# A change to a kernel

A Trainium2 kernel in Tile for eight cores. Each change is traced through the code before it is run; then its result is given, and at the end why.

## The inputs

From the reference program:

~~~python
kernel_name = 'mk_flamingo_gated_d1_seqx_r4_84fd6c'
~~~

The reference program's inputs, by name, type and shape, before any split over the cores:

~~~text
x: bfloat16 [4, 1024, 256]
ctx_768: bfloat16 [4, 77, 192]
g_xattn: bfloat16 [1]
g_ffn: bfloat16 [1]
L0_xattn_ln1_g: bfloat16 [256]
L0_xattn_ln1_b: bfloat16 [256]
L0_xattn_ln2_g: bfloat16 [192]
L0_xattn_ln2_b: bfloat16 [192]
L0_xattn_Wq: bfloat16 [256, 256]
L0_xattn_bq: bfloat16 [256]
L0_xattn_Wk: bfloat16 [192, 256]
L0_xattn_bk: bfloat16 [256]
L0_xattn_Wv: bfloat16 [192, 256]
L0_xattn_bv: bfloat16 [256]
L0_xattn_Wo: bfloat16 [256, 256]
L0_xattn_bo: bfloat16 [256]
L0_ffn_gate_w: bfloat16 [256, 8]
L0_ffn_gate_b: bfloat16 [8]
L0_ffn_w1: bfloat16 [8, 256, 1024]
L0_ffn_b1: bfloat16 [8, 1024]
L0_ffn_w2: bfloat16 [8, 1024, 256]
L0_ffn_b2: bfloat16 [8, 256]
~~~

## The kernel

This version passes the check below.

~~~python
from concourse import bass, mybir
F32 = mybir.dt.float32
BF = mybir.dt.bfloat16
F16 = mybir.dt.float16
I32 = mybir.dt.int32
U32 = mybir.dt.uint32
AF = mybir.ActivationFunctionType
ALU = mybir.AluOpType
AX = mybir.AxisListType
ET = mybir.EngineType
EPS = 1e-5
def input_shard_spec():
    return {
        "x": (("core_a", "core_b"), "hbm", None),
        "ctx_768": (("core_a", "core_b"), None, None),
    }
def kernel(tc, ins, outs):
    nc = tc.nc
    V, S, T, G = nc.vector, nc.scalar, nc.tensor, nc.gpsimd
    out = outs[0]
    ins = {k: v[tuple(slice(None) for _ in v.shape)] for k, v in ins.items()}
    with (
        tc.sbuf_pool(name="const", bufs=1) as cp,
        tc.sbuf_pool(name="work", bufs=2) as wp,
        tc.psum_pool(name="ps", bufs=1) as pp,
        tc.manual_schedule(),
    ):
        def st(shape, dt=BF, name="t"):
            return cp.tile(shape, dt, name=name)
        def pm(shape, dt=F32, tag="m", bufs=2, name="pm"):
            return pp.tile(shape, dt, name=name, tag=tag, bufs=bufs)
        S.preload_act_table_set("natural_log_exp_and_others")
        xa = "L0_xattn_"
        ca = st([128, 8], BF, "ca")
        cb = st([128, 8], BF, "cb")
        gg = st([128, 2], BF, "gg")
        V.memset(ca[:], 0.0)
        def colload(eng, t, i, key, p=128):
            eng.dma_start(out=t[:p, i:i + 2], in_=ins[key].rearrange("(k p) -> p k", p=p))
        def wload(key, p, name):
            w = st([p, 2, 256], BF, name)
            nc.sync.dma_start(out=w[:], in_=ins[xa + key].rearrange("(k p) e -> p k e", p=p))
            return w
        w1, w2 = [None] * 8, [None] * 8
        def load_w1(e):
            w1[e] = st([128, 2, 1024], BF, f"w1_{e}")
            nc.sync.dma_start(out=w1[e][:], in_=ins["L0_ffn_w1"][e].rearrange("(k p) h -> p k h", p=128))
        def load_w2(e):
            w2[e] = st([128, 8, 256], BF, f"w2_{e}")
            nc.sync.dma_start(out=w2[e][:], in_=ins["L0_ffn_w2"][e].rearrange("(c p) d -> p c d", p=128))
        ctx = st([77, 192], BF, "ctx")
        nc.sync.dma_start(out=ctx[:], in_=ins["ctx_768"][0])
        x_sb = [st([128, 2, 256], BF, f"x{h}") for h in range(2)]
        xv = ins["x"][0].rearrange("(h p j) d -> h p j d", h=2, j=2)
        nc.sync.dma_start(out=x_sb[0][:], in_=xv[0])
        colload(nc.sync, ca, 0, xa + "ln2_g", 96)
        wk = wload("Wk", 96, "wk")
        wq = wload("Wq", 128, "wq")
        colload(nc.sync, cb, 0, xa + "ln1_g")
        wv = wload("Wv", 96, "wv")
        wo = wload("Wo", 128, "wo")
        colload(nc.sync, cb, 6, xa + "bo")
        bo = st([1, 256], BF, "bo")
        nc.sync.dma_start(out=bo[:], in_=ins[xa + "bo"].unsqueeze(0))
        gw = st([128, 2, 8], BF, "gw")
        nc.sync.dma_start(out=gw[:], in_=ins["L0_ffn_gate_w"].rearrange("(k p) e -> p k e", p=128))
        load_w1(0)
        nc.sync.dma_start(out=x_sb[1][:], in_=xv[1])
        b1r = st([64, 128], BF, "b1r")
        nc.sync.dma_start(out=b1r[:], in_=ins["L0_ffn_b1"].rearrange("e (c f) -> (e c) f", f=128))
        gbb = st([128, 8], BF, "gbb")
        nc.sync.dma_start(out=gbb[:], in_=ins["L0_ffn_gate_b"].unsqueeze(0).broadcast_to([128, 8]))
        load_w2(0)
        b2 = st([8, 256], BF, "b2")
        nc.sync.dma_start(out=b2[:], in_=ins["L0_ffn_b2"])
        for e in range(1, 8):
            load_w1(e)
            load_w2(e)
        colload(G, ca, 2, xa + "ln2_b", 96)
        io1 = st([128, 256], F16, "io1")
        G.iota(io1[:], pattern=[[1, 256]], base=1, channel_multiplier=0, allow_small_or_imprecise_dtypes=True)
        iop = st([128, 1], F32, "iop")
        G.iota(iop[:], pattern=[[0, 1]], base=1, channel_multiplier=1, allow_small_or_imprecise_dtypes=True)
        colload(G, ca, 4, xa + "bk")
        colload(G, cb, 2, xa + "ln1_b")
        colload(G, cb, 4, xa + "bq")
        colload(G, ca, 6, xa + "bv")
        G.dma_start(out=gg[:, 0:1], in_=ins["g_xattn"].unsqueeze(0).broadcast_to([128, 1]))
        G.dma_start(out=gg[:, 1:2], in_=ins["g_ffn"].unsqueeze(0).broadcast_to([128, 1]))
        io8 = st([128, 2, 2, 8], F32, "io8")
        G.iota(io8[:], pattern=[[0, 2], [0, 2], [1, 8]], base=0, channel_multiplier=0, allow_small_or_imprecise_dtypes=True)
        ones = st([128, 128], BF, "ones")
        V.memset(ones[:], 1.0)
        o256 = st([128, 128], BF, "o256")
        V.memset(o256[:], 1.0 / 256)
        ybank = [pp.tile([128, 2, 2, 128], F32, name=f"yb{i}") for i in range(2)]
        for yb in ybank:
            V.memset(yb[:], 0.0)
        ident = st([128, 128], BF, "ident")
        U = st([128, 128], BF, "U")
        AG = [st([128, 88], BF, f"AG{k}") for k in range(2)]
        VOG = st([77, 264], BF, "VOG")
        tg = st([128, 2], F32, "tg")
        kT = [st([128, 88], BF, f"kT{k}") for k in range(2)]
        vT = [st([128, 77], BF, f"vT{k}") for k in range(2)]
        for k in range(2):
            V.memset(kT[k][:], 0.0)
        bqp = st([128, 2], BF, "bqp")
        eps = st([128, 2], F32, "eps")
        V.memset(eps[:, 0:1], EPS)
        V.memset(eps[:, 1:2], EPS * EPS)
        def rstd(dst, var):
            S.activation(dst, var, AF.Ln, bias=eps[:dst.shape[0], 0:1])
            S.activation(dst, dst, AF.Exp, scale=-0.5)
        H = [dict() for _ in range(2)]
        def attn(h):
            d = H[h]
            def t(shape, dt, name):
                return st(shape, dt, f"{name}{h}")
            x = x_sb[h]
            mv = t([128, 2, 2], F32, "mvx")
            bb = [t([128, 6], F32, f"bb{j}_") for j in range(2)]
            V.bn_stats(out=bb[0][:], in_=x[:, 0, :])
            yield
            V.bn_stats(out=bb[1][:], in_=x[:, 1, :])
            for j in range(2):
                V.bn_aggr(out=mv[:, j, :], in_=bb[j][:])
            vv = t([128, 2], F32, "vv")
            rs = t([128, 2], F32, "rsx")
            S.activation(vv[:], mv[:, :, 1], AF.Ln, bias=eps[:, 1:2], scale=1.0 + EPS)
            S.activation(rs[:], vv[:], AF.Exp, scale=-0.5)
            sd = t([128, 2], F32, "sdx")
            S.activation(sd[:], vv[:], AF.Exp, scale=0.5)
            yield
            z = t([128, 2, 256], BF, "z")
            for j in range(2):
                V.tensor_scalar(out=z[:, j, :], in0=x[:, j, :], scalar1=mv[:, j, 0:1], scalar2=rs[:, j:j + 1], op0=ALU.subtract, op1=ALU.mult)
            yield
            pt = pm([128, 2, 2, 128], BF)
            for j in range(2):
                for k in range(2):
                    T.transpose(pt[:, k, j, :], z[:, j, k * 128:(k + 1) * 128], ident[:])
            yield
            zT = t([128, 2, 2, 128], BF, "zT")
            V.tensor_copy(out=zT[:], in_=pt[:])
            yield
            ps = pm([128, 2, 88], F32)
            for j in range(2):
                for k in range(2):
                    T.matmul(ps[:, j, 0:85], lhsT=zT[:, k, j, :], rhs=AG[k][:, 0:85], start=(k == 0), stop=False)
                for k in range(2):
                    T.matmul(ps[:, j, 0:85], lhsT=bqp[:, k:k + 1].to_broadcast([128, 128]), rhs=kT[k][:, 0:85], start=False, stop=(k == 1))
            yield
            nm = t([128, 2], F32, "nm")
            V.tensor_reduce(out=nm[:], in_=ps[:, :, 0:77], axis=AX.X, op=ALU.min)
            P = t([128, 2, 77], BF, "P")
            sm = t([128, 2], F32, "sm")
            for j in range(2):
                S.activation(P[:, j, :], ps[:, j, 0:77], AF.Exp, bias=nm[:, j:j + 1], scale=-1.0, accum_out=sm[:, j:j + 1])
            yield
            Pn = t([128, 2, 77], BF, "Pn")
            for j in range(2):
                V.reciprocal(out=sm[:, j:j + 1], in_=sm[:, j:j + 1])
                V.tensor_scalar(out=Pn[:, j, :], in0=P[:, j, :], scalar1=sm[:, j:j + 1], scalar2=None, op0=ALU.mult)
            lgz = t([128, 2, 8], F32, "lgz")
            V.tensor_tensor(out=lgz[:], in0=ps[:, :, 77:85], in1=sd[:].unsqueeze(2).to_broadcast([128, 2, 8]), op=ALU.mult)
            yield
            pP = pm([128, 2, 128], BF)
            for j in range(2):
                T.transpose(pP[:77, j, :], Pn[:, j, :], ident[:])
            yield
            PT = t([77, 2, 128], BF, "PT")
            V.tensor_copy(out=PT[:], in_=pP[:77])
            yield
            pos_ = []
            for j in range(2):
                po = pm([128, 264], F32)
                T.matmul(po[:, 0:256], lhsT=ident[:], rhs=x[:, j, :], start=True, stop=False)
                T.matmul(po[:, 0:256], lhsT=PT[:, j, :], rhs=VOG[:, 0:256], start=False, stop=True)
                T.matmul(po[:, 256:264], lhsT=PT[:, j, :], rhs=VOG[:, 256:264], start=True, stop=True)
                pos_.append(po)
            yield
            x2 = t([128, 2, 256], F32, "x2")
            mv2 = t([128, 2, 2], F32, "mv2")
            lg = t([128, 2, 8], F32, "lg")
            bc = [t([128, 6], F32, f"bc{j}_") for j in range(2)]
            for j in range(2):
                V.bn_stats(out=bc[j][:], in_=pos_[j][:, 0:256])
                V.tensor_tensor(out=lg[:, j, :], in0=pos_[j][:, 256:264], in1=lgz[:, j, :], op=ALU.add)
            for j in range(2):
                V.bn_aggr(out=mv2[:, j, :], in_=bc[j][:])
            rs2 = t([128, 2], F32, "rs2")
            rstd(rs2[:], mv2[:, :, 1])
            yield
            nmr = t([128, 2], F32, "nmr")
            xn = t([128, 2, 256], BF, "xn")
            V.scalar_tensor_tensor(out=nmr[:], in0=mv2[:, :, 0], scalar=-1.0, in1=rs2[:], op0=ALU.mult, op1=ALU.mult)
            for j in range(2):
                V.scalar_tensor_tensor(out=lg[:, j, :], in0=lg[:, j, :], scalar=rs2[:, j:j + 1], in1=gbb[:], op0=ALU.mult, op1=ALU.add)
            S.activation(xn[:, 1, :], pos_[1][:, 0:256], AF.Identity, bias=nmr[:, 1:2], scale=rs2[:, 1:2])
            m8 = t([128, 2, 8], F32, "m8")
            ix = t([128, 2, 8], U32, "ix")
            for j in range(2):
                V.max(out=m8[:, j, :], in_=lg[:, j, :])
            for j in range(2):
                V.max_index(out=ix[:, j, :], in_max=m8[:, j, :], in_values=lg[:, j, :])
            yield
            oh = t([128, 2, 2, 8], F32, "oh")
            V.tensor_tensor(out=oh[:], in0=io8[:], in1=ix[:, :, 0:2].unsqueeze(3).to_broadcast([128, 2, 2, 8]), op=ALU.is_equal)
            sel = t([128, 2, 8], BF, "sel")
            V.tensor_tensor(out=sel[:], in0=oh[:, :, 0, :], in1=oh[:, :, 1, :], op=ALU.add)
            V.tensor_scalar(out=xn[:, 0, :], in0=pos_[0][:, 0:256], scalar1=mv2[:, 0, 0:1], scalar2=rs2[:, 0:1], op0=ALU.subtract, op1=ALU.mult)
            S.copy(x2[:, 1, :], pos_[1][:, 0:256])
            S.copy(x2[:, 0, :], pos_[0][:, 0:256])
            yield
            pr = pm([128, 2, 2, 8], F32, *(("xg", 1) if h == 0 else ("m", 2)))
            T.matmul(pr[:, 1], lhsT=ones[:], rhs=sel[:], start=True, stop=True)
            T.matmul(pr[:, 0], lhsT=U[:], rhs=sel[:], start=True, stop=True)
            yield
            row = t([1, 3, 8], I32, "row")
            lr1 = t([128, 2, 8], F32, "lr1")
            ex = t([128, 2, 8], F32, "ex")
            V.memset(ex[:], 0.0)
            cnt = t([1, 8], F32, "cnt")
            V.tensor_scalar(out=cnt[:], in0=pr[0:1, 1, 0, :], scalar1=1.0, scalar2=None, op0=ALU.max)
            V.tensor_tensor(out=lr1[:], in0=pr[:, 0], in1=sel[:], op=ALU.mult)
            V.tensor_tensor(out=row[:, 1, :], in0=cnt[:], in1=pr[0:1, 1, 1, :], op=ALU.max)
            d.update(xn=xn, lr1=lr1, x2=x2)
            sx(h, 0, V)
            yield
            for j in range(2):
                V.tensor_tensor_scan(out=ex[:, j, 1:8], data0=ones[:, 0:7], data1=pr[:, 1, j, 0:7], initial=0.0, op0=ALU.mult, op1=ALU.add)
            V.tensor_scalar(out=row[:, 0:3:2, :], in0=ex[0:1], scalar1=1.0, scalar2=None, op0=ALU.add)
            flat = row[:].rearrange("p a e -> p (a e)")
            why = "token counts of one 128-token tile (clamped to at least 1), and 1 + their running sums"
            def vload(a, b, eng):
                return nc.values_load_multi_w_load_instructions(flat[0:1, a:b], engines=[eng], min_val=1, max_val=257, skip_runtime_bounds_check_because=why)[1]
            npe = vload(8, 16, ET.PE)
            dv = vload(8, 16, ET.DVE)
            ac = vload(0, 24, ET.Activation)
            d.update(npe=npe, nac=ac[8:16], b=(ac[0:8], ac[16:24]), ndv=dv)
            sx(h, 1, V)
            t1 = t([128, 2, 8], F32, "t1")
            V.tensor_tensor(out=t1[:], in0=ex[:], in1=pr[:, 0], op=ALU.add)
            for e in range(2, 8):
                sx(h, e, G)
            d["ysl"] = [t([128, 2, 392], BF, f"ysl{j}_") for j in range(2)]
            yield
            t2 = t([128, 2, 2, 8], F32, "t2")
            V.tensor_tensor(out=t2[:], in0=oh[:], in1=t1[:].unsqueeze(2).to_broadcast([128, 2, 2, 8]), op=ALU.mult)
            ge = t([128, 2, 8], F32, "ge")
            V.tensor_tensor(out=ge[:], in0=m8[:], in1=m8[:, :, 0:1].to_broadcast([128, 2, 8]), op=ALU.subtract)
            S.activation(ge[:], ge[:], AF.Exp)
            pos = t([128, 2, 2], F32, "pos")
            V.tensor_reduce(out=pos[:], in_=t2[:], axis=AX.X, op=ALU.add)
            yield
            gs = t([128, 2], F32, "gs")
            V.tensor_reduce(out=gs[:], in_=ge[:], axis=AX.X, op=ALU.add)
            V.reciprocal(out=gs[:], in_=gs[:])
            V.tensor_scalar(out=gs[:], in0=gs[:], scalar1=tg[:, 1:2], scalar2=None, op0=ALU.mult)
            gt = t([128, 2, 2], F32, "gt")
            V.tensor_tensor(out=gt[:], in0=ge[:, :, 0:2], in1=gs[:].unsqueeze(2).to_broadcast([128, 2, 2]), op=ALU.mult)
            yield
            V.tensor_tensor(out=oh[:], in0=oh[:], in1=gt[:].unsqueeze(3).to_broadcast([128, 2, 2, 8]), op=ALU.mult)
            gm = t([128, 2, 8], BF, "gm")
            V.tensor_tensor(out=gm[:], in0=oh[:, :, 0, :], in1=oh[:, :, 1, :], op=ALU.add)
            d["GT"] = []
            d["gT"] = []
            for j in range(2):
                Gm = t([128, 2, 256], BF, f"Gm{j}_")
                for c in range(2):
                    V.tensor_scalar(out=Gm[:, c, :], in0=io1[:], scalar1=pos[:, j, c:c + 1], scalar2=gt[:, j, c:c + 1], op0=ALU.is_equal, op1=ALU.mult)
                    yield
                pGT = pm([128, 3, 128], F32)
                T.matmul(pGT[:8, 2, :], lhsT=gm[:, j, :], rhs=ident[:], start=True, stop=True)
                for sb in range(2):
                    for c in range(2):
                        T.matmul(pGT[:, sb, :], lhsT=Gm[:, c, sb * 128:(sb + 1) * 128], rhs=ident[:], start=(c == 0), stop=(c == 1))
                yield
                GT = t([128, 2, 128], BF, f"GT{j}_")
                S.copy(GT[:], pGT[:, 0:2, :])
                gT = t([8, 128], BF, f"gT{j}_")
                V.tensor_copy(out=gT[:], in_=pGT[:8, 2, :])
                d["GT"].append(GT)
                d["gT"].append(gT)
                yield
        def sx(h, e, eng):
            Sx = st([128, 2, 128], BF, f"Sx{h}_{e}")
            for j in range(2):
                eng.tensor_scalar(out=Sx[:, j, :], in0=io1[:, 0:128], scalar1=H[h]["lr1"][:, j, e:e + 1], scalar2=None, op0=ALU.is_equal)
            H[h][f"S{e}"] = Sx
        bs = st([77, 6], F32, "bs")
        mvc = st([77, 2], F32, "mvc")
        rsc = st([77, 1], F32, "rsc")
        V.bn_stats(out=bs[:], in_=ctx[:])
        V.bn_aggr(out=mvc[:], in_=bs[:])
        rstd(rsc[:], mvc[:, 1:2])
        V.tensor_scalar(out=ident[:], in0=io1[:, 0:128], scalar1=iop[:, 0:1], scalar2=None, op0=ALU.is_equal)
        genA = attn(0)
        next(genA)
        zc = st([77, 192], BF, "zc")
        V.tensor_scalar(out=zc[:], in0=ctx[:], scalar1=mvc[:, 0:1], scalar2=rsc[:, 0:1], op0=ALU.subtract, op1=ALU.mult)
        pz = [pm([96, 128], BF) for k in range(2)]
        for k in range(2):
            T.transpose(pz[k][:, :77], zc[:, k * 96:(k + 1) * 96], ident[:77, :77])
        pq = pm([128, 2, 256], BF, "xg", 1)
        for ek in range(2):
            for dk in range(2):
                T.transpose(pq[:, ek, dk * 128:(dk + 1) * 128], wq[:, dk, ek * 128:(ek + 1) * 128], ident[:])
        caf = st([128, 8], F32, "caf")
        V.tensor_copy(out=caf[:, 0:4], in_=ca[:, 0:4])
        next(genA)
        x2T = [st([96, 77], BF, f"x2T{k}") for k in range(2)]
        S.activation(x2T[1][:], pz[1][:, :77], AF.Identity, bias=caf[:96, 3:4], scale=caf[:96, 1:2])
        V.tensor_scalar(out=x2T[0][:], in0=pz[0][:, :77], scalar1=caf[:96, 0:1], scalar2=caf[:96, 2:3], op0=ALU.mult, op1=ALU.add)
        def proj(w, tags):
            ps_ = []
            for m in range(2):
                p = pm([128, 77], F32, *tags[m])
                for k in range(2):
                    T.matmul(p[:], lhsT=w[:, k, m * 128:(m + 1) * 128], rhs=x2T[k][:], start=(k == 0), stop=(k == 1))
                ps_.append(p)
            return ps_
        def proj_out(p, dst, bc):
            V.tensor_scalar(out=dst[0][:, 0:77], in0=p[0][:], scalar1=caf[:, bc:bc + 1], scalar2=None, op0=ALU.add)
            S.activation(dst[1][:, 0:77], p[1][:], AF.Identity, bias=caf[:, bc + 1:bc + 2])
        ph_, m_, xg_ = ("ph", 3), ("m", 2), ("xg", 1)
        wqT = st([128, 2, 256], BF, "wqT")
        S.copy(wqT[:], pq[:])
        pk = proj(wk, (ph_, ph_))
        V.tensor_copy(out=caf[:, 4:6], in_=ca[:, 4:6])
        proj_out(pk, kT, 4)
        next(genA)
        cbf = st([128, 8], F32, "cbf")
        V.tensor_copy(out=cbf[:, 0:6], in_=cb[:, 0:6])
        g1n = st([128, 2], F32, "g1n")
        V.tensor_scalar(out=g1n[:], in0=cbf[:, 0:2], scalar1=-1.0 / 16, scalar2=None, op0=ALU.mult)
        pbq = pm([128, 2], F32)
        for m in range(2):
            for k in range(2):
                T.matmul(pbq[:, m:m + 1], lhsT=wq[:, k, m * 128:(m + 1) * 128], rhs=cb[:, 2 + k:3 + k], start=(k == 0), stop=(k == 1))
        pA = [pm([128, 77], F32, *tg_) for tg_ in (ph_, xg_)]
        for dk in range(2):
            for ek in range(2):
                T.matmul(pA[dk][:], lhsT=wqT[:, ek, dk * 128:(dk + 1) * 128], rhs=kT[ek][:, 0:77], start=(ek == 0), stop=(ek == 1))
        next(genA)
        for k in range(2):
            V.tensor_copy(out=AG[k][:, 77:85], in_=gw[:, k, :])
        bqf = st([128, 2], F32, "bqf")
        V.tensor_add(bqf[:], pbq[:], cbf[:, 4:6])
        V.tensor_scalar(out=bqp[:], in0=bqf[:], scalar1=-1.0 / 16, scalar2=None, op0=ALU.mult)
        V.tensor_scalar(out=AG[0][:, 0:77], in0=pA[0][:], scalar1=g1n[:, 0:1], scalar2=None, op0=ALU.mult)
        S.activation(AG[1][:, 0:77], pA[1][:], AF.Copy, scale=g1n[:, 1:2])
        next(genA)
        pv = proj(wv, (ph_, ph_))
        next(genA)
        V.tensor_copy(out=caf[:, 6:8], in_=ca[:, 6:8])
        proj_out(pv, vT, 6)
        S.activation(tg[:], gg[:], AF.Exp, scale=2.0)
        V.tensor_scalar(out=tg[:], in0=tg[:], scalar1=1.0, scalar2=None, op0=ALU.add)
        V.reciprocal(out=tg[:], in_=tg[:])
        V.tensor_scalar(out=tg[:], in0=tg[:], scalar1=-2.0, scalar2=1.0, op0=ALU.mult, op1=ALU.add)
        V.tensor_copy(out=cbf[:, 6:8], in_=cb[:, 6:8])
        next(genA)
        pVT = pm([128, 2, 128], F32, "ph", 3)
        for dk in range(2):
            for ek in range(2):
                T.matmul(pVT[:, dk, :77], lhsT=wo[:, ek, dk * 128:(dk + 1) * 128], rhs=vT[ek][:], start=(ek == 0), stop=(ek == 1))
        pg = pm([128, 8], F32, "xg", 1)
        for k in range(2):
            T.matmul(pg[:], lhsT=o256[:], rhs=gw[:, k, :], start=(k == 0), stop=(k == 1))
        pVO = pm([128, 256], F32, "ph", 3)
        for ek in range(2):
            T.matmul(pVO[:77, :], lhsT=vT[ek][:], rhs=wo[:, ek, :], start=(ek == 0), stop=False)
        T.matmul(pVO[:77, :], lhsT=ones[0:1, :77], rhs=bo[:], start=False, stop=True)
        gwm = st([128, 8], F32, "gwm")
        V.tensor_copy(out=gwm[:], in_=pg[:])
        gwc = st([128, 2, 8], BF, "gwc")
        V.tensor_tensor(out=gwc[:], in0=gw[:], in1=gwm[:].unsqueeze(1).to_broadcast([128, 2, 8]), op=ALU.subtract)
        VOT = st([128, 2, 77], BF, "VOT")
        for dk in range(2):
            V.tensor_scalar(out=VOT[:, dk, :], in0=pVT[:, dk, :77], scalar1=cbf[:, 6 + dk:7 + dk], scalar2=tg[:, 0:1], op0=ALU.add, op1=ALU.mult)
        S.activation(VOG[:, 0:256], pVO[:77, :], AF.Copy, scale=tg[:77, 0:1])
        next(genA)
        pvg = pm([128, 8], F32, "xg", 1)
        for dk in range(2):
            T.matmul(pvg[:77, :], lhsT=VOT[:, dk, :], rhs=gwc[:, dk, :], start=(dk == 0), stop=(dk == 1))
        next(genA)
        V.tensor_copy(out=VOG[:, 256:264], in_=pvg[:77, :])
        next(genA)
        V.tensor_scalar(out=U[:], in0=io1[:, 0:128], scalar1=iop[:, 0:1], scalar2=None, op0=ALU.is_ge)
        pb1 = pm([128, 64], BF, "xg", 1)
        T.transpose(pb1[:], b1r[:], ident[:64, :64])
        b1c = st([128, 64], F32, "b1c")
        S.copy(b1c[:], pb1[:])
        while "ysl" not in H[0]:
            next(genA)
        gens = [attn(1), genA]
        def pump(n=1):
            for _ in range(n):
                while gens:
                    try:
                        next(gens[0])
                        break
                    except StopIteration:
                        gens.pop(0)
        order = [(0, 0), (0, 1), (0, 2), (0, 3), (0, 4), (1, 0), (1, 1), (0, 5), (1, 2), (1, 3), (0, 6), (1, 4), (1, 5), (0, 7), (1, 6), (1, 7)]
        N = len(order)
        state = [dict() for _ in order]
        cr = {}
        for nm_, eng in (("T", T), ("S", S), ("V", V)):
            cr[nm_] = [eng.to_reg(v) for v in (1, 128, 2, 4)]
        def shp(k, n, m):
            one, c128, two, four = cr[k]
            tail = [(one, one), (one, one)]
            if m == 1:
                return [(one, n), (one, one)] + tail
            return [(one, n), (c128, two if m == 2 else four)] + tail
        def shapes(h, e):
            d = H[h]
            if e % 2 == 0:
                T.move_shape([T.shape_register(h * 16 + 2 * e + i) for i in range(4)], [shp("T", d["npe"][e + i // 2], 1 + i % 2) for i in range(4)])
                V.move_shape([V.shape_register(h * 16 + 2 * e + i) for i in range(4)], [shp("V", d["ndv"][e + i // 2], (2, 4)[i % 2]) for i in range(4)])
            if e % 4 == 0:
                S.move_shape([S.shape_register(h * 8 + e + i) for i in range(4)], [shp("S", d["nac"][e + i], 2) for i in range(4)])
        def gather(s):
            h, e = order[s]
            d = H[h]
            shapes(h, e)
            q = state[s]
            p1, q["p2"] = T.shape_register(h * 16 + 2 * e), T.shape_register(h * 16 + 2 * e + 1)
            q["v2"], v4 = V.shape_register(h * 16 + 2 * e), V.shape_register(h * 16 + 2 * e + 1)
            q["a2"] = S.shape_register(h * 8 + e)
            Sx = d[f"S{e}"]
            xg = pm([128, 2, 2, 128], F32, "xg", 1, name="xg")
            for dh in range(2):
                for j in range(2):
                    T.matmul(xg[:, dh, j, :].shape_from_register(p1), lhsT=d["xn"][:, j, dh * 128:(dh + 1) * 128], rhs=Sx[:, j, :].shape_from_register(p1), start=True, stop=True)
            xgT = wp.tile([128, 2, 2, 128], BF, name="xgT")
            V.tensor_copy(xgT[:].rearrange("p a b c -> p (a b c)").shape_from_register(v4), xg[:].rearrange("p a b c -> p (a b c)").shape_from_register(v4))
            q["xgT"] = xgT
            q["hT"] = wp.tile([128, 8, 256], BF, name="hT")
        def up(s, c):
            h, e = order[s]
            q = state[s]
            hT = q["hT"]
            ph = pm([128, 256], F32, "ph", 3, name="ph")
            for k in range(2):
                T.matmul(ph[:].shape_from_register(q["p2"]), lhsT=w1[e][:, k, c * 128:(c + 1) * 128], rhs=q["xgT"][:, k].rearrange("p a b -> p (a b)").shape_from_register(q["p2"]), start=(k == 0), stop=(k == 1))
            bias = b1c[:, e * 8 + c:e * 8 + c + 1]
            if c % 2:
                S.activation(hT[:, c, :].shape_from_register(q["a2"]), ph[:].shape_from_register(q["a2"]), AF.Relu, bias=bias)
            else:
                V.tensor_scalar(out=hT[:, c, :].shape_from_register(q["v2"]), in0=ph[:].shape_from_register(q["v2"]), scalar1=bias, scalar2=0.0, op0=ALU.add, op1=ALU.max)
        def down(s, i):
            h, e = order[s]
            q = state[s]
            for m in (2 * i, 2 * i + 1):
                dh, c = m // 8, m % 8
                o = ybank[s % 2][:, dh].rearrange("p a b -> p (a b)").shape_from_register(q["p2"])
                T.matmul(o, lhsT=w2[e][:, c, dh * 128:(dh + 1) * 128], rhs=q["hT"][:, c, :].shape_from_register(q["p2"]), start=(c == 0), stop=(c == 7))
        def keep(s):
            h, e = order[s]
            d = H[h]
            yb = ybank[s % 2]
            for j in range(2):
                S.copy(d["ysl"][j][:, :, bass.ds(d["b"][j][e], 128)], yb[:, :, j, :])
        def combine(h):
            d = H[h]
            o = st([128, 2, 256], BF, f"o{h}")
            d["o"] = o
            for j in range(2):
                py = pm([128, 2, 256], BF)
                for sb in range(2):
                    for dh in range(2):
                        T.transpose(py[:, sb, dh * 128:(dh + 1) * 128], d["ysl"][j][:, dh, 1 + sb * 128:1 + (sb + 1) * 128], ident[:])
                yield
                yt = wp.tile([128, 2, 256], BF, name="yt")
                (V.tensor_copy if j == 0 else S.copy)(yt[:], py[:])
                yield
                po = pm([128, 256], F32)
                T.matmul(po[:], lhsT=d["gT"][j][:], rhs=b2[:], start=True, stop=False)
                for sb in range(2):
                    T.matmul(po[:], lhsT=d["GT"][j][:, sb, :], rhs=yt[:, sb, :], start=False, stop=(sb == 1))
                yield
                V.tensor_tensor(out=o[:, j, :], in0=po[:], in1=d["x2"][:, j, :], op=ALU.add)
                yield
            emit(h)
        def emit(h):
            every = st([128, 8, 512], BF, f"every{h}")
            o = H[h]["o"][:].rearrange("p j d -> p (j d)")
            with tc.collective(replica_groups=[list(range(8))], shared_outs=[every[:]], sems=1) as cc:
                (recv,) = cc.sems
                inc = cc.remote_dma_broadcast_einops(every[:], o, remote_sem=recv, repeat="R p f -> S p R f")
                cc.wait_inc(recv, inc, acquire=[every[:]])
            ov = out[:, :, :].rearrange("b (h2 h p j) d -> h p (b h2) (j d)", h2=2, h=2, j=2)[h]
            nc.sync.dma_start(out=ov, in_=every[:])
        last = {0: max(s for s in range(N) if order[s][0] == 0), 1: N - 1}
        def ready(s):
            h, e = order[s]
            if h == 1:
                while "ysl" not in H[1]:
                    pump()
        gather(0)
        for s in range(-1, N + 1):
            if s + 2 < N:
                ready(s + 2)
            for c in range(8):
                if s + 1 < N:
                    up(s + 1, c)
                if 0 <= s < N:
                    down(s, c)
                if c == 1 and 0 <= s - 1:
                    keep(s - 1)
                    for h in range(2):
                        if s - 1 == last[h]:
                            pump(100)
                            gens.append(combine(h))
                if c == 3 and s + 2 < N:
                    gather(s + 2)
                pump()
        pump(100)
~~~

## The check

Each version is built for the chip and then run in the instruction-level simulator with its race detector on. The run must end, and the outputs must be finite and agree with the reference within bounds. A version can fail by a data race, a semaphore race, a deadlock, NaN or inf, wrong values, a read of memory that it has not written, or a refusal by the build. The simulator fills memory that was never written with NaN and refuses most reads of bytes that still belong to an earlier tile. Tile gives a tile its slot at its first write; tiles of one tag take their slots in the order in which the code first writes them, while other ready work may be reordered; a deadlock over slots is found when the kernel is built.

## Change 1, to the kernel above

~~~diff
--- before.py
+++ after.py
@@ -56,6 +56,7 @@
         colload(nc.sync, ca, 0, xa + "ln2_g", 96)
         wk = wload("Wk", 96, "wk")
         wq = wload("Wq", 128, "wq")
+        nc.sync.dma_start(out=x_sb[1][:], in_=xv[1])
         colload(nc.sync, cb, 0, xa + "ln1_g")
         wv = wload("Wv", 96, "wv")
         wo = wload("Wo", 128, "wo")
@@ -65,7 +66,6 @@
         gw = st([128, 2, 8], BF, "gw")
         nc.sync.dma_start(out=gw[:], in_=ins["L0_ffn_gate_w"].rearrange("(k p) e -> p k e", p=128))
         load_w1(0)
-        nc.sync.dma_start(out=x_sb[1][:], in_=xv[1])
         b1r = st([64, 128], BF, "b1r")
         nc.sync.dma_start(out=b1r[:], in_=ins["L0_ffn_b1"].rearrange("e (c f) -> (e c) f", f=128))
         gbb = st([128, 8], BF, "gbb")
@@ -93,9 +93,8 @@
         V.memset(ones[:], 1.0)
         o256 = st([128, 128], BF, "o256")
         V.memset(o256[:], 1.0 / 256)
-        ybank = [pp.tile([128, 2, 2, 128], F32, name=f"yb{i}") for i in range(2)]
-        for yb in ybank:
-            V.memset(yb[:], 0.0)
+        for i in range(2):
+            V.memset(pm([128, 512], F32, "y", 2)[:], 0.0)
         ident = st([128, 128], BF, "ident")
         U = st([128, 128], BF, "U")
         AG = [st([128, 88], BF, f"AG{k}") for k in range(2)]
@@ -113,11 +112,13 @@
             S.activation(dst, var, AF.Ln, bias=eps[:dst.shape[0], 0:1])
             S.activation(dst, dst, AF.Exp, scale=-0.5)
         H = [dict() for _ in range(2)]
+        JOINT = slice(2, 7)
         def attn(h):
             d = H[h]
             def t(shape, dt, name):
                 return st(shape, dt, f"{name}{h}")
             x = x_sb[h]
+            tag = ("m", 2) if h == 0 else ("y", 2)
             mv = t([128, 2, 2], F32, "mvx")
             bb = [t([128, 6], F32, f"bb{j}_") for j in range(2)]
             V.bn_stats(out=bb[0][:], in_=x[:, 0, :])
@@ -134,17 +135,17 @@
             yield
             z = t([128, 2, 256], BF, "z")
             for j in range(2):
-                V.tensor_scalar(out=z[:, j, :], in0=x[:, j, :], scalar1=mv[:, j, 0:1], scalar2=rs[:, j:j + 1], op0=ALU.subtract, op1=ALU.mult)
-            yield
-            pt = pm([128, 2, 2, 128], BF)
+                (V if h == 0 else G).tensor_scalar(out=z[:, j, :], in0=x[:, j, :], scalar1=mv[:, j, 0:1], scalar2=rs[:, j:j + 1], op0=ALU.subtract, op1=ALU.mult)
+            yield
+            pt = pm([128, 2, 2, 128], BF, *tag)
             for j in range(2):
                 for k in range(2):
                     T.transpose(pt[:, k, j, :], z[:, j, k * 128:(k + 1) * 128], ident[:])
             yield
             zT = t([128, 2, 2, 128], BF, "zT")
-            V.tensor_copy(out=zT[:], in_=pt[:])
-            yield
-            ps = pm([128, 2, 88], F32)
+            (V.tensor_copy if h == 0 else S.copy)(zT[:], pt[:])
+            yield
+            ps = pm([128, 2, 88], F32, *tag)
             for j in range(2):
                 for k in range(2):
                     T.matmul(ps[:, j, 0:85], lhsT=zT[:, k, j, :], rhs=AG[k][:, 0:85], start=(k == 0), stop=False)
@@ -165,7 +166,7 @@
             lgz = t([128, 2, 8], F32, "lgz")
             V.tensor_tensor(out=lgz[:], in0=ps[:, :, 77:85], in1=sd[:].unsqueeze(2).to_broadcast([128, 2, 8]), op=ALU.mult)
             yield
-            pP = pm([128, 2, 128], BF)
+            pP = pm([128, 2, 128], BF, *tag)
             for j in range(2):
                 T.transpose(pP[:77, j, :], Pn[:, j, :], ident[:])
             yield
@@ -213,7 +214,7 @@
             S.copy(x2[:, 1, :], pos_[1][:, 0:256])
             S.copy(x2[:, 0, :], pos_[0][:, 0:256])
             yield
-            pr = pm([128, 2, 2, 8], F32, *(("xg", 1) if h == 0 else ("m", 2)))
+            pr = pm([128, 2, 2, 8], F32, "ph" if h == 0 else "m", 4 if h == 0 else 2)
             T.matmul(pr[:, 1], lhsT=ones[:], rhs=sel[:], start=True, stop=True)
             T.matmul(pr[:, 0], lhsT=U[:], rhs=sel[:], start=True, stop=True)
             yield
@@ -224,7 +225,11 @@
             cnt = t([1, 8], F32, "cnt")
             V.tensor_scalar(out=cnt[:], in0=pr[0:1, 1, 0, :], scalar1=1.0, scalar2=None, op0=ALU.max)
             V.tensor_tensor(out=lr1[:], in0=pr[:, 0], in1=sel[:], op=ALU.mult)
-            V.tensor_tensor(out=row[:, 1, :], in0=cnt[:], in1=pr[0:1, 1, 1, :], op=ALU.max)
+            V.tensor_tensor(out=cnt[:], in0=cnt[:], in1=pr[0:1, 1, 1, :], op=ALU.max)
+            V.tensor_copy(out=row[:, 1, :], in_=cnt[:])
+            if h == 1:
+                V.tensor_tensor(out=row[:, 1, JOINT], in0=cnt[:, JOINT], in1=H[0]["cnt"][:, JOINT], op=ALU.max)
+            d["cnt"] = cnt
             d.update(xn=xn, lr1=lr1, x2=x2)
             sx(h, 0, V)
             yield
@@ -296,14 +301,14 @@
         V.bn_aggr(out=mvc[:], in_=bs[:])
         rstd(rsc[:], mvc[:, 1:2])
         V.tensor_scalar(out=ident[:], in0=io1[:, 0:128], scalar1=iop[:, 0:1], scalar2=None, op0=ALU.is_equal)
-        genA = attn(0)
+        genA, genB = attn(0), attn(1)
         next(genA)
         zc = st([77, 192], BF, "zc")
         V.tensor_scalar(out=zc[:], in0=ctx[:], scalar1=mvc[:, 0:1], scalar2=rsc[:, 0:1], op0=ALU.subtract, op1=ALU.mult)
         pz = [pm([96, 128], BF) for k in range(2)]
         for k in range(2):
             T.transpose(pz[k][:, :77], zc[:, k * 96:(k + 1) * 96], ident[:77, :77])
-        pq = pm([128, 2, 256], BF, "xg", 1)
+        pq = pm([128, 2, 256], BF, "ph", 4)
         for ek in range(2):
             for dk in range(2):
                 T.transpose(pq[:, ek, dk * 128:(dk + 1) * 128], wq[:, dk, ek * 128:(ek + 1) * 128], ident[:])
@@ -313,6 +318,8 @@
         x2T = [st([96, 77], BF, f"x2T{k}") for k in range(2)]
         S.activation(x2T[1][:], pz[1][:, :77], AF.Identity, bias=caf[:96, 3:4], scale=caf[:96, 1:2])
         V.tensor_scalar(out=x2T[0][:], in0=pz[0][:, :77], scalar1=caf[:96, 0:1], scalar2=caf[:96, 2:3], op0=ALU.mult, op1=ALU.add)
+        next(genB)
+        next(genB)
         def proj(w, tags):
             ps_ = []
             for m in range(2):
@@ -324,13 +331,14 @@
         def proj_out(p, dst, bc):
             V.tensor_scalar(out=dst[0][:, 0:77], in0=p[0][:], scalar1=caf[:, bc:bc + 1], scalar2=None, op0=ALU.add)
             S.activation(dst[1][:, 0:77], p[1][:], AF.Identity, bias=caf[:, bc + 1:bc + 2])
-        ph_, m_, xg_ = ("ph", 3), ("m", 2), ("xg", 1)
+        ph_, m_, xg_ = ("ph", 4), ("m", 2), ("ph", 4)
         wqT = st([128, 2, 256], BF, "wqT")
         S.copy(wqT[:], pq[:])
         pk = proj(wk, (ph_, ph_))
         V.tensor_copy(out=caf[:, 4:6], in_=ca[:, 4:6])
         proj_out(pk, kT, 4)
         next(genA)
+        next(genB)
         cbf = st([128, 8], F32, "cbf")
         V.tensor_copy(out=cbf[:, 0:6], in_=cb[:, 0:6])
         g1n = st([128, 2], F32, "g1n")
@@ -361,18 +369,20 @@
         V.reciprocal(out=tg[:], in_=tg[:])
         V.tensor_scalar(out=tg[:], in0=tg[:], scalar1=-2.0, scalar2=1.0, op0=ALU.mult, op1=ALU.add)
         V.tensor_copy(out=cbf[:, 6:8], in_=cb[:, 6:8])
-        next(genA)
-        pVT = pm([128, 2, 128], F32, "ph", 3)
+        next(genB)
+        next(genA)
+        pVT = pm([128, 2, 128], F32, "ph", 4)
         for dk in range(2):
             for ek in range(2):
                 T.matmul(pVT[:, dk, :77], lhsT=wo[:, ek, dk * 128:(dk + 1) * 128], rhs=vT[ek][:], start=(ek == 0), stop=(ek == 1))
-        pg = pm([128, 8], F32, "xg", 1)
+        pg = pm([128, 8], F32, "ph", 4)
         for k in range(2):
             T.matmul(pg[:], lhsT=o256[:], rhs=gw[:, k, :], start=(k == 0), stop=(k == 1))
-        pVO = pm([128, 256], F32, "ph", 3)
+        pVO = pm([128, 256], F32, "ph", 4)
         for ek in range(2):
             T.matmul(pVO[:77, :], lhsT=vT[ek][:], rhs=wo[:, ek, :], start=(ek == 0), stop=False)
         T.matmul(pVO[:77, :], lhsT=ones[0:1, :77], rhs=bo[:], start=False, stop=True)
+        next(genB)
         gwm = st([128, 8], F32, "gwm")
         V.tensor_copy(out=gwm[:], in_=pg[:])
         gwc = st([128, 2, 8], BF, "gwc")
@@ -382,89 +392,104 @@
             V.tensor_scalar(out=VOT[:, dk, :], in0=pVT[:, dk, :77], scalar1=cbf[:, 6 + dk:7 + dk], scalar2=tg[:, 0:1], op0=ALU.add, op1=ALU.mult)
         S.activation(VOG[:, 0:256], pVO[:77, :], AF.Copy, scale=tg[:77, 0:1])
         next(genA)
-        pvg = pm([128, 8], F32, "xg", 1)
+        pvg = pm([128, 8], F32, "ph", 4)
         for dk in range(2):
             T.matmul(pvg[:77, :], lhsT=VOT[:, dk, :], rhs=gwc[:, dk, :], start=(dk == 0), stop=(dk == 1))
         next(genA)
+        next(genA)
+        next(genB)
         V.tensor_copy(out=VOG[:, 256:264], in_=pvg[:77, :])
         next(genA)
+        next(genA)
+        next(genB)
         V.tensor_scalar(out=U[:], in0=io1[:, 0:128], scalar1=iop[:, 0:1], scalar2=None, op0=ALU.is_ge)
-        pb1 = pm([128, 64], BF, "xg", 1)
+        pb1 = pm([128, 64], BF, "ph", 4)
         T.transpose(pb1[:], b1r[:], ident[:64, :64])
         b1c = st([128, 64], F32, "b1c")
+        next(genA)
+        next(genB)
         S.copy(b1c[:], pb1[:])
-        while "ysl" not in H[0]:
-            next(genA)
-        gens = [attn(1), genA]
+        next(genA)
+        next(genB)
+        next(genA)
+        next(genA)
+        next(genB)
+        next(genA)
+        next(genB)
+        next(genA)
+        assert "ysl" in H[0]
+        gens = [genB, genA]
         def pump(n=1):
             for _ in range(n):
                 while gens:
                     try:
                         next(gens[0])
+                        if gens[0] is genB and "ysl" in H[1] and len(gens) == 2:
+                            gens.reverse()
                         break
                     except StopIteration:
                         gens.pop(0)
-        order = [(0, 0), (0, 1), (0, 2), (0, 3), (0, 4), (1, 0), (1, 1), (0, 5), (1, 2), (1, 3), (0, 6), (1, 4), (1, 5), (0, 7), (1, 6), (1, 7)]
+        TILES = {"A": (0, 1), "B": (2, 3), "AB": (0, 1, 2, 3)}
+        order = [("A", 0), ("A", 1), ("B", 0), ("B", 1)] + [("AB", e) for e in range(2, 7)] + [("A", 7), ("B", 7)]
         N = len(order)
         state = [dict() for _ in order]
         cr = {}
-        for nm_, eng in (("T", T), ("S", S), ("V", V)):
-            cr[nm_] = [eng.to_reg(v) for v in (1, 128, 2, 4)]
+        for k, eng in (("T", T), ("S", S), ("V", V)):
+            cr[k] = [eng.to_reg(v) for v in (1, 128, 2, 4)]
         def shp(k, n, m):
             one, c128, two, four = cr[k]
-            tail = [(one, one), (one, one)]
-            if m == 1:
-                return [(one, n), (one, one)] + tail
-            return [(one, n), (c128, two if m == 2 else four)] + tail
-        def shapes(h, e):
-            d = H[h]
-            if e % 2 == 0:
-                T.move_shape([T.shape_register(h * 16 + 2 * e + i) for i in range(4)], [shp("T", d["npe"][e + i // 2], 1 + i % 2) for i in range(4)])
-                V.move_shape([V.shape_register(h * 16 + 2 * e + i) for i in range(4)], [shp("V", d["ndv"][e + i // 2], (2, 4)[i % 2]) for i in range(4)])
-            if e % 4 == 0:
-                S.move_shape([S.shape_register(h * 8 + e + i) for i in range(4)], [shp("S", d["nac"][e + i], 2) for i in range(4)])
+            dim1 = {1: (one, one), 2: (c128, two), 4: (c128, four)}[m]
+            return [(one, n), dim1, (one, one), (one, one)]
+        def shapes(s):
+            g, e = order[s]
+            d = H[0 if g == "A" else 1]
+            ss = [s] if s + 1 == N or s in (N - 2,) else [s, s + 1]
+            T.move_shape([T.shape_register(2 * q + i) for q in ss for i in range(2)], [shp("T", d["npe"][order[q][1]], (1, len(TILES[order[q][0]]))[i]) for q in ss for i in range(2)])
+            for k, eng, key in (("S", S, "nac"), ("V", V, "ndv")):
+                eng.move_shape([eng.shape_register(q) for q in ss], [shp(k, d[key][order[q][1]], len(TILES[order[q][0]])) for q in ss])
         def gather(s):
-            h, e = order[s]
-            d = H[h]
-            shapes(h, e)
+            g, e = order[s]
+            tiles = TILES[g]
+            if s % 2 == 0 or s == N - 1:
+                shapes(s)
             q = state[s]
-            p1, q["p2"] = T.shape_register(h * 16 + 2 * e), T.shape_register(h * 16 + 2 * e + 1)
-            q["v2"], v4 = V.shape_register(h * 16 + 2 * e), V.shape_register(h * 16 + 2 * e + 1)
-            q["a2"] = S.shape_register(h * 8 + e)
-            Sx = d[f"S{e}"]
-            xg = pm([128, 2, 2, 128], F32, "xg", 1, name="xg")
+            p1, q["p"] = T.shape_register(2 * s), T.shape_register(2 * s + 1)
+            q["a"], q["v"] = S.shape_register(s), V.shape_register(s)
+            xgT = wp.tile([128, 2, 512], BF, name="xgT")
             for dh in range(2):
-                for j in range(2):
-                    T.matmul(xg[:, dh, j, :].shape_from_register(p1), lhsT=d["xn"][:, j, dh * 128:(dh + 1) * 128], rhs=Sx[:, j, :].shape_from_register(p1), start=True, stop=True)
-            xgT = wp.tile([128, 2, 2, 128], BF, name="xgT")
-            V.tensor_copy(xgT[:].rearrange("p a b c -> p (a b c)").shape_from_register(v4), xg[:].rearrange("p a b c -> p (a b c)").shape_from_register(v4))
+                xg = pm([128, 4, 128], F32, "ph", 4, name="xg")
+                for k, i in enumerate(tiles):
+                    d, j = H[i // 2], i % 2
+                    T.matmul(xg[:, k, :].shape_from_register(p1), lhsT=d["xn"][:, j, dh * 128:(dh + 1) * 128], rhs=d[f"S{e}"][:, j, :].shape_from_register(p1), start=True, stop=True)
+                V.tensor_copy(xgT[:, dh, :].shape_from_register(q["v"]), xg[:].rearrange("p b c -> p (b c)").shape_from_register(q["v"]))
             q["xgT"] = xgT
-            q["hT"] = wp.tile([128, 8, 256], BF, name="hT")
+            q["hT"] = wp.tile([128, 8, 512], BF, name="hT")
         def up(s, c):
-            h, e = order[s]
+            e = order[s][1]
             q = state[s]
             hT = q["hT"]
-            ph = pm([128, 256], F32, "ph", 3, name="ph")
+            ph = pm([128, 512], F32, "ph", 4, name="ph")
             for k in range(2):
-                T.matmul(ph[:].shape_from_register(q["p2"]), lhsT=w1[e][:, k, c * 128:(c + 1) * 128], rhs=q["xgT"][:, k].rearrange("p a b -> p (a b)").shape_from_register(q["p2"]), start=(k == 0), stop=(k == 1))
+                T.matmul(ph[:].shape_from_register(q["p"]), lhsT=w1[e][:, k, c * 128:(c + 1) * 128], rhs=q["xgT"][:, k, :].shape_from_register(q["p"]), start=(k == 0), stop=(k == 1))
             bias = b1c[:, e * 8 + c:e * 8 + c + 1]
-            if c % 2:
-                S.activation(hT[:, c, :].shape_from_register(q["a2"]), ph[:].shape_from_register(q["a2"]), AF.Relu, bias=bias)
+            if c in (2, 5, 7):
+                S.activation(hT[:, c, :].shape_from_register(q["a"]), ph[:].shape_from_register(q["a"]), AF.Relu, bias=bias)
             else:
-                V.tensor_scalar(out=hT[:, c, :].shape_from_register(q["v2"]), in0=ph[:].shape_from_register(q["v2"]), scalar1=bias, scalar2=0.0, op0=ALU.add, op1=ALU.max)
+                V.tensor_scalar(out=hT[:, c, :].shape_from_register(q["v"]), in0=ph[:].shape_from_register(q["v"]), scalar1=bias, scalar2=0.0, op0=ALU.add, op1=ALU.max)
         def down(s, i):
-            h, e = order[s]
+            e = order[s][1]
             q = state[s]
             for m in (2 * i, 2 * i + 1):
                 dh, c = m // 8, m % 8
-                o = ybank[s % 2][:, dh].rearrange("p a b -> p (a b)").shape_from_register(q["p2"])
-                T.matmul(o, lhsT=w2[e][:, c, dh * 128:(dh + 1) * 128], rhs=q["hT"][:, c, :].shape_from_register(q["p2"]), start=(c == 0), stop=(c == 7))
-        def keep(s):
-            h, e = order[s]
-            d = H[h]
-            yb = ybank[s % 2]
-            for j in range(2):
-                S.copy(d["ysl"][j][:, :, bass.ds(d["b"][j][e], 128)], yb[:, :, j, :])
+                if c == 0:
+                    q["y"] = pm([128, 512], F32, "y", 2, name="y")
+                    q[f"y{dh}"] = q["y"]
+                T.matmul(q["y"][:].shape_from_register(q["p"]), lhsT=w2[e][:, c, dh * 128:(dh + 1) * 128], rhs=q["hT"][:, c, :].shape_from_register(q["p"]), start=(c == 0), stop=(c == 7))
+        def keep(s, dh):
+            g, e = order[s]
+            for k, i in enumerate(TILES[g]):
+                d, j = H[i // 2], i % 2
+                S.copy(d["ysl"][j][:, dh, bass.ds(d["b"][j][e], 128)], state[s][f"y{dh}"][:, k * 128:(k + 1) * 128])
         def combine(h):
             d = H[h]
             o = st([128, 2, 256], BF, f"o{h}")
@@ -495,27 +520,26 @@
                 cc.wait_inc(recv, inc, acquire=[every[:]])
             ov = out[:, :, :].rearrange("b (h2 h p j) d -> h p (b h2) (j d)", h2=2, h=2, j=2)[h]
             nc.sync.dma_start(out=ov, in_=every[:])
-        last = {0: max(s for s in range(N) if order[s][0] == 0), 1: N - 1}
-        def ready(s):
-            h, e = order[s]
-            if h == 1:
+        gather(0)
+        for s in range(-1, N + 1):
+            if s + 2 < N and order[s + 2][0] != "A":
                 while "ysl" not in H[1]:
                     pump()
-        gather(0)
-        for s in range(-1, N + 1):
-            if s + 2 < N:
-                ready(s + 2)
             for c in range(8):
                 if s + 1 < N:
                     up(s + 1, c)
                 if 0 <= s < N:
                     down(s, c)
                 if c == 1 and 0 <= s - 1:
-                    keep(s - 1)
-                    for h in range(2):
-                        if s - 1 == last[h]:
-                            pump(100)
-                            gens.append(combine(h))
+                    keep(s - 1, 1)
+                    if s - 1 == N - 2:
+                        pump(100)
+                        gens.append(combine(0))
+                    if s - 1 == N - 1:
+                        pump(100)
+                        gens.append(combine(1))
+                if c == 5 and 0 <= s < N:
+                    keep(s, 0)
                 if c == 3 and s + 2 < N:
                     gather(s + 2)
                 pump()
~~~

### Trace

1. Hunks in order.
- The load of `x_sb[1]` moves earlier on the sync queue.
- `ybank` is replaced by tag "y" (2 slots), with two memset tiles.
- `attn(1)` puts pt, ps and pP on "y", z on GpSimd and the zT copy on ScalarE.
- `pr`, `pq`, `pg`, `pvg` and `pb1` move from "xg" to "ph", now 4 slots.
- `row[:, 1, JOINT]` for h=1 takes a maximum over both halves, experts 2 to 6.
- `genB` is interleaved by hand with `genA`, and `pump` may reverse them.
- `order` now has 11 entries with groups A, B and AB. `shapes`, `gather`, `up`, `down` and `keep` are rewritten for up to four tiles.
- The tail schedules the two combines.

2. Space. PSUM was m 2 + xg 1 + ph 3 + yb 2 = 8 banks. Now it is m 2 + ph 4 + y 2 = 8. A `[128, 512]` F32 tile is 2048 bytes, one bank. hT grows from 4 to 8 KiB per buffer, two buffers, so 8 KiB more per partition. With w1 and w2 at 32 KiB each and `every` at 16 KiB, SBUF stays far below 208 KiB.

3. Engine legality. The GpSimd z instruction reads x, mv and rs, all in SBUF, and writes SBUF. The zT copy on ScalarE reads PSUM, which that engine may do. Largest shape registers: T 2*10+1 = 21, S and V 10; the old code used up to 31 on T and V and 15 on S.

4. Can the interleaving read something early? Numbering segments by yields, B1 to B3 need only x_sb[1], `eps` and B's own tiles such as mv and rs. B6 reads AG, bqp and kT. It is called after A10, and AG was written before A5. A11 and B11 read VOG; the copy of `VOG[:, 256:264]` stands before A11. A15 reads U, written before A13. After `S.copy(b1c...)` the calls are A14, B9, A15, A16, B10, A17, B11, A18; `d["ysl"]` is set in A17, so the assert holds. The read of `H[0]["cnt"]` sits in B16, after A16.

5. Slots of "m". Successive tiles: pz twice, pbq, A's pt, ps, pP, two po, then B's two po. A's po tiles end with the x2 copies in A14, ahead of B11. B's pr takes the slot of one of B's two po tiles, both last read in B14. The reversal happens after B17, where t1 is the last reader of B's pr, so A's pGT meets no waiting cycle.

6. Slots of "y". B's pt, ps and pP end with PT in B10, before the main loop. In `down`, y for dh=0 is first written at c=0 and dh=1 at c=4. `keep(s, 0)` stands at c=5, after m=7 was issued at c=3; `keep(s, 1)` stands at c=1 of the next trip. At trip s+1, c=0, the slot needed is that of y(s,0), whose reader is already issued; at c=4 it is that of y(s,1), likewise. No cycle.

7. Does `keep` read unwritten columns? It reads 128 columns per tile, `state[s][f"y{dh}"][:, k * 128:(k + 1) * 128]`, while the matmuls write n columns of each. Columns n to 127 hold zeros or older results. The whole of both banks was written by the two memsets, so they are not NaN. The slot passes to the new y at its first matmul, on which `keep` depends. Whether ownership is counted per slot or per byte is not printed; per byte, this would be refused. The surplus columns land in ysl and are overwritten by the next expert's block, since experts ascend for every tile. A last block beginning at most at 257 ends below 392.

8. Group shapes. For AB, n must cover four tiles: `row[:, 1, JOINT]` with `JOINT = slice(2, 7)` gives H[1] the joint maximum for experts 2 to 6. Expert 7 keeps the maximum of H[1]'s own two tiles.

9. Run `gather`/`shapes` by hand, N = 11. `shapes` runs for `s % 2 == 0 or s == N - 1`: s = 0, 2, 4, 6, 8, 10.
- s=0: ss = [0, 1], both A, d = H[0]. Right.
- s=2: ss = [2, 3], both B, d = H[1]. Right.
- s=4: ("AB",2) and ("AB",3), d = H[1] with joint counts. s=6 likewise.
- s=8: order[8] = ("AB", 6), so d = H[1]. Neither `s + 1 == N` (9) nor `s in (N - 2,)` (9) holds, so ss = [8, 9].
- order[9] = ("A", 7). Its registers come from `d["npe"][7]`, `d["nac"][7]` and `d["ndv"][7]`, all of H[1].
- s=10: ss = [10], d = H[1], group B. Right.

10. Does anything reset step 9's registers? `gather(9)` is odd and is not N-1, so `shapes(9)` is never called and the `N - 2` clause is dead. Thus tiles 0 and 1, expert 7, run with the larger count of tiles 2 and 3.

11. Consequence. If the count for tile 0 or 1 exceeds that n, its last tokens are never gathered, multiplied or written. `keep(9, dh)` then copies older columns of the y bank into ysl inside the real range, because expert 7's base comes correctly from H[0]. No later expert overwrites them, and `combine(0)` reads columns 1 to 256 and weights them by GT. The result is finite but wrong. If H[1]'s count is at least as large, surplus columns are harmless.

12. How likely? x is sharded over the cores, and each of eight cores has its own four token counts for expert 7. All eight would need the second half's maximum to be no smaller than the first's, which is improbable with routed random data. The race detector sees no disorder, since registers and banks are ordered normally.

13. Remaining tail. `combine(0)` is queued after `keep(9, 1)` at trip 10, and `combine(1)` after `keep(10, 1)` at trip 11. Both follow the final keep for their tiles.

14. Forecast. The strongest fault is the length for ("A", 7) taken from the other half: tokens are replaced by old finite y data, so wrong values are expected. The rival is a refusal of `keep`'s surplus columns, if ownership is followed byte by byte; the covering memsets and the slot rule speak against it. A pass would need favourable counts on every core or a small gate.

Verdict before the run: it gives wrong values (chance of passing: 14 in 100).

### Result

The version read memory that it had not written, or went out of bounds.

~~~text
concourse.bass_interp.WorkerFailure: Worker process crashed during simulation: 1 (exit code 1), 2 (exit code 1), 3 (exit code 1), 4 (exit code 1), 5 (exit code 1), 6 (exit code 1), 7 (exit code 1), 8 (exit code 1)
Worker 1 raised RuntimeError: Attempt to read data for psum tensor y_843 (id: 43) accessed memory that's potentially conflicting with
- pm_188 (line 31, id: 2)
- pm_374 (line 31, id: 21)
~~~

## Trying a fix

Step 7 names it: `keep` reads past the columns written in `y_843`, into bytes still held by `pm_188` and `pm_374`, likely a memset tile and B's `ps`. Two persistent banks, zeroed after B10, supply owned bytes. Steps 9 and 10 name the wrong counts, mended too.

~~~diff
--- before.py
+++ after.py
@@ -94,6 +94,4 @@
         o256 = st([128, 128], BF, "o256")
         V.memset(o256[:], 1.0 / 256)
-        for i in range(2):
-            V.memset(pm([128, 512], F32, "y", 2)[:], 0.0)
         ident = st([128, 128], BF, "ident")
         U = st([128, 128], BF, "U")
@@ -419,4 +417,7 @@
         next(genA)
         assert "ysl" in H[0]
+        ybank = [pm([128, 512], F32, "y", 2, name="yb") for _ in range(2)]
+        for yb in ybank:
+            V.memset(yb[:], 0.0)
         gens = [genB, genA]
         def pump(n=1):
@@ -444,5 +445,5 @@
             g, e = order[s]
             d = H[0 if g == "A" else 1]
-            ss = [s] if s + 1 == N or s in (N - 2,) else [s, s + 1]
+            ss = [s] if s >= N - 3 else [s, s + 1]
             T.move_shape([T.shape_register(2 * q + i) for q in ss for i in range(2)], [shp("T", d["npe"][order[q][1]], (1, len(TILES[order[q][0]]))[i]) for q in ss for i in range(2)])
             for k, eng, key in (("S", S, "nac"), ("V", V, "ndv")):
@@ -451,5 +452,5 @@
             g, e = order[s]
             tiles = TILES[g]
-            if s % 2 == 0 or s == N - 1:
+            if s % 2 == 0 or s >= N - 3:
                 shapes(s)
             q = state[s]
@@ -482,13 +483,10 @@
             for m in (2 * i, 2 * i + 1):
                 dh, c = m // 8, m % 8
-                if c == 0:
-                    q["y"] = pm([128, 512], F32, "y", 2, name="y")
-                    q[f"y{dh}"] = q["y"]
-                T.matmul(q["y"][:].shape_from_register(q["p"]), lhsT=w2[e][:, c, dh * 128:(dh + 1) * 128], rhs=q["hT"][:, c, :].shape_from_register(q["p"]), start=(c == 0), stop=(c == 7))
+                T.matmul(ybank[dh][:].shape_from_register(q["p"]), lhsT=w2[e][:, c, dh * 128:(dh + 1) * 128], rhs=q["hT"][:, c, :].shape_from_register(q["p"]), start=(c == 0), stop=(c == 7))
         def keep(s, dh):
             g, e = order[s]
             for k, i in enumerate(TILES[g]):
                 d, j = H[i // 2], i % 2
-                S.copy(d["ysl"][j][:, dh, bass.ds(d["b"][j][e], 128)], state[s][f"y{dh}"][:, k * 128:(k + 1) * 128])
+                S.copy(d["ysl"][j][:, dh, bass.ds(d["b"][j][e], 128)], ybank[dh][:, k * 128:(k + 1) * 128])
         def combine(h):
             d = H[h]
~~~

Every column that `keep` reads now belongs to a tile that a memset covered whole. The tiles take the same two "y" slots once B's `pt`, `ps` and `pP` have been read, so PSUM stays at 8 banks. Each half is copied out before its bank's next first matmul in program order. Entry 9 now gets its counts from `H[0]`. The risk left is a different fault in the long interleaving that this refusal hid. Chance of passing: 85 in 100.

The patched version passed the check.

The run confirms that two lasting, fully zeroed banks satisfy the check; the patched version was not run on a chip. For y the patch only quiets the check: `keep` still copies the same surplus columns. It gives up the fresh y tile for each half. The count hunks for ("A", 7) correct a real slip in the code, but no run tested them alone, so their effect on these inputs is not proven.

## Why change 1 failed

The rule is the check's: most reads of bytes that still belong to an earlier tile are refused, and `keep`'s `S.copy` is such a read. Before the change, `ybank` lived for the whole kernel, and its memsets stood under the same tiles that `keep` read. The surplus columns are finite, and the next expert's block overwrites them or they lie beyond the real tokens, so only the checker objects, apart from expert 7; this is an inference from the code (chip: not run).

The trace in hindsight. Step 7 went wrong. It reached the very columns, then set them aside: "Whether ownership is counted per slot or per byte is not printed". The check does print it: the simulator "refuses most reads of bytes that still belong to an earlier tile". The step let the old memsets cover a new tile, but they were written under other tiles; a new `pm` tile owns only what its own writes reach. Step 14 then ranked the refusal below wrong values with "the covering memsets and the slot rule speak against it". That is false, and this read comes at the first keep, long before expert 7.

The fault of steps 9 to 11 is in the printed code. The failing run stopped before its values could be compared, and the patched version mends it together with the banks.

To carry over. When a long-lived PSUM buffer becomes rotating tiles of a tag, compare the columns written under each new tile with those read from it; a memset under an earlier tile of the slot does not make the unwritten columns readable for the check.
